# A change to a kernel

A Trainium2 kernel in raw Bass. Each change is traced through the code before it is run; then its result is given, and at the end why.

## The inputs

From the reference program:

~~~python
kernel_name = 'mk_adaln_ffn_d1_seqx_r8_30df48'
_drawn_inputs = setup_inputs
def setup_inputs(seed: int=0):
    np.random.seed(seed)
    _w = jnp.asarray
    def _rec_inputs():
        import jax
        import jax.numpy as jnp
        _rk = jax.random.key(seed)
        x = -7.109e-05 + 0.9999 * jax.random.normal(jax.random.fold_in(_rk, 1), (8, 128, 512), jnp.float32)
        _lenS = 128 - jax.random.randint(jax.random.fold_in(_rk, 7), (8,), 0, max(1, 128 // 4) + 1, jnp.int32)
        _lenS2 = 128 - jax.random.randint(jax.random.fold_in(_rk, 8), (8,), 0, max(1, 128 // 4) + 1, jnp.int32)
        itok_B_0_15 = jax.random.randint(jax.random.fold_in(_rk, 11), (8,), 0, 16, jnp.int32)
        return (x, itok_B_0_15)
    x, itok_B_0_15 = _rec_inputs()
    def _L0_cond_setup():
        import jax, jax.numpy as jnp
        import numpy as np
        SCALING = 16.0 / 16
        key = jax.random.key(seed)
        k1, k2, k3, k4, k5 = jax.random.split(key, 5)
        B, S, D_IN, D_OUT, R, N_ADPT = (8, 256, 512, 512, 16, 16)
        x = jax.random.normal(k1, (B, S, D_IN), dtype=jnp.float32)
        adapter_indices = jax.random.randint(k2, (B,), 0, N_ADPT, dtype=jnp.int32)
        W = jax.random.normal(k3, (D_IN, D_OUT), dtype=jnp.float32) * 0.02
        lora_A = jax.random.normal(k4, (N_ADPT, D_IN, R), dtype=jnp.float32) * 0.02
        lora_B = jax.random.normal(k5, (N_ADPT, R, D_OUT), dtype=jnp.float32) * 0.02
        return {'x': x, 'adapter_indices': adapter_indices, 'W': W, 'lora_A': lora_A, 'lora_B': lora_B}
    _L0_cond_all = _L0_cond_setup()
    _L0_cond_in = {k: v for k, v in _L0_cond_all.items() if k in ('W', 'lora_A', 'lora_B')}
    del _L0_cond_all
    def _L0_ffn_setup():
        import jax, jax.numpy as jnp
        import numpy as np
        BATCH, TOK, DIM, OUT = (4, 256, 512, 512)
        E, R, TOP_K = (8, 16, 2)
        SCALING = 16.0 / R
        key = jax.random.key(seed)
        ks = jax.random.split(key, 6)
        return {'x': jax.random.normal(ks[0], (BATCH, TOK, DIM), dtype=jnp.float32), 'W_base': jax.random.normal(ks[1], (OUT, DIM), dtype=jnp.float32) / np.sqrt(DIM), 'b_base': jax.random.normal(ks[2], (OUT,), dtype=jnp.float32) * 0.01, 'W_gate': jax.random.normal(ks[3], (E, DIM), dtype=jnp.float32) * 0.01, 'A': jax.random.normal(ks[4], (E, R, DIM), dtype=jnp.float32) / np.sqrt(DIM), 'B': jax.random.normal(ks[5], (OUT, OUT // OUT * R * 0 + R), dtype=jnp.float32)[None].repeat(E, 0) * 0.0 + jax.random.normal(ks[5], (E, OUT, R), dtype=jnp.float32) * 0.02}
    _L0_ffn_all = _L0_ffn_setup()
    _L0_ffn_in = {k: v for k, v in _L0_ffn_all.items() if k in ('W_base', 'b_base', 'W_gate', 'A', 'B')}
    del _L0_ffn_all
    return {'x': x, 'itok_B_0_15': itok_B_0_15, 'L0_cond_W': _L0_cond_in['W'], 'L0_cond_lora_A': _L0_cond_in['lora_A'], 'L0_cond_lora_B': _L0_cond_in['lora_B'], 'L0_ffn_W_base': _L0_ffn_in['W_base'], 'L0_ffn_b_base': _L0_ffn_in['b_base'], 'L0_ffn_W_gate': _L0_ffn_in['W_gate'], 'L0_ffn_A': _L0_ffn_in['A'], 'L0_ffn_B': _L0_ffn_in['B']}
def setup_inputs(seed=0):
    import zlib
    import numpy as np
    out = dict(_drawn_inputs(seed))
    spreads = {}
    factors = {'L0_ffn_b_base': 6.242, 'L0_ffn_W_gate': 7.537}
    for name, (base, spread) in spreads.items():
        noise = np.random.default_rng([zlib.crc32(name.encode()), seed]).standard_normal(out[name].shape)
        drawn = base * np.exp(spread * noise) if base else spread * noise
        out[name] = jnp.asarray(drawn.astype(out[name].dtype))
    for name, factor in factors.items():
        out[name] = (out[name] * factor).astype(out[name].dtype)
    return out
~~~

## The kernel

This version passes the check below.

~~~python
from contextlib import ExitStack
import concourse.bass as bass
from concourse import mybir
F32 = mybir.dt.float32
F32R = mybir.dt.float32r
U32 = mybir.dt.uint32
ALU = mybir.AluOpType
ACT = mybir.ActivationFunctionType
P = 128
NT = 8
D = 512
KC = D // P
R = 16
NA = 16
E = 8
ER = E * R
GH = E + ER
WIDE = GH + D
HALF = D // 2
LEFT = GH + HALF
OWN = R + LEFT
TOP = 2
PAIRS = NT // 2
Q = 64
ONES = 3 * R
ROWS = ONES + 2
COLS = Q + ROWS
FIRST = D - P
WARM_UPS = 24
X_EARLY = 4
DMA = 16
def adaln_ffn_kernel(nc, x_t, itok, fold_in, lora, ffn_b, bias, out):
    ctx = ExitStack()
    with ctx:
        def sb(name, shape, dt=F32):
            return ctx.enter_context(nc.sbuf_tensor(name, shape, dt))
        def sem(name):
            return ctx.enter_context(nc.semaphore(name))
        w_raw = sb("w_raw", [P, KC, D + WIDE])
        lora_raw = sb("lora_raw", [P, NT, 2 * KC * R])
        x_raw = sb("x_raw", [P, NT, KC, P])
        ffn_b_raw = sb("ffn_b_raw", [P, D])
        bias_raw = sb("bias_raw", [1, D])
        wt_hi = sb("wt_hi", [P, KC, D], F32R)
        wt_lo = sb("wt_lo", [P, KC, D], F32R)
        wg_hi = sb("wg_hi", [P, KC, WIDE], F32R)
        wg_lo = sb("wg_lo", [P, KC, WIDE], F32R)
        lb_hi = sb("lb_hi", [P, KC, 2, PAIRS, R], F32R)
        lb_lo = sb("lb_lo", [P, KC, 2, PAIRS, R], F32R)
        x_hi = sb("x_hi", [P, NT, KC, P], F32R)
        x_lo = sb("x_lo", [P, NT, KC, P], F32R)
        ffn_b_hi = sb("ffn_b_hi", [P, D], F32R)
        ffn_b_lo = sb("ffn_b_lo", [P, D], F32R)
        bias_hi = sb("bias_hi", [1, D], F32R)
        bias_lo = sb("bias_lo", [1, D], F32R)
        cl_hi = sb("cl_hi", [P, KC, OWN + R], F32R)
        cl_lo = sb("cl_lo", [P, KC, OWN + R], F32R)
        cr_hi = sb("cr_hi", [P, KC, HALF], F32R)
        cr_lo = sb("cr_lo", [P, KC, HALF], F32R)
        bw_hi = sb("bw_hi", [P, WIDE], F32R)
        bw_lo = sb("bw_lo", [P, WIDE], F32R)
        bw_rows = sb("bw_rows", [P, PAIRS, WIDE], F32R)
        xa_rows = sb("xa_rows", [P, 2, P])
        xa_t = sb("xa_t", [P, 2, P], F32R)
        top_val = sb("top_val", [P, 2, 8])
        top_idx = sb("top_idx", [P, 2, 8], U32)
        top_diff = sb("top_diff", [P, 2, TOP])
        top_exp = sb("top_exp", [P, 2, TOP])
        top_sum = sb("top_sum", [P, 2, 1])
        top_rcp = sb("top_rcp", [P, 2, 1])
        onehot = sb("onehot", [P, 2, TOP, E])
        weighted = sb("weighted", [P, 2, TOP, E])
        route = sb("route", [P, 2, E])
        hw = sb("hw", [P, 2, ER])
        hw_hi = sb("hw_hi", [P, 2, P], F32R)
        hw_lo = sb("hw_lo", [P, 2, P], F32R)
        y_out = sb("y_out", [P, NT, D])
        table_warm = sb("table_warm", [P, 1])
        ident = sb("ident", [P, P])
        expert_id = sb("expert_id", [P, E])
        bank = [ctx.enter_context(nc.psum_tensor(f"bank{i}", [P, 512], F32)) for i in range(8)]
        left_bank = bank[0:3] + bank[7:8]
        right_bank = bank[4:6]
        t1_bank, t2_bank = bank[3], bank[6]
        bwl_bank, bwr_bank = bank[6], bank[7]
        w_first_loaded = sem("w_first_loaded")
        wa_loaded = [sem(f"wa_loaded{m}") for m in range(KC)]
        wb_loaded = [sem(f"wb_loaded{m}") for m in range(KC)]
        x_loaded = [sem(f"x_loaded{t}") for t in range(NT)]
        lora_loaded, ffn_b_loaded, bias_loaded = sem("lora_loaded"), sem("ffn_b_loaded"), sem("bias_loaded")
        ident_zero, ident_ready, const_ready, pads_ready = (
            sem("ident_zero"), sem("ident_ready"), sem("const_ready"), sem("pads_ready"))
        w_hi_done, w_lo_done = sem("w_hi_done"), sem("w_lo_done")
        gh0_hi_done, gh0_lo_done = sem("gh0_hi_done"), sem("gh0_lo_done")
        lb_hi_done, lb_lo_done = sem("lb_hi_done"), sem("lb_lo_done")
        x_hi_done, x_lo_done = sem("x_hi_done"), sem("x_lo_done")
        ffn_b_hi_done, ffn_b_lo_done = sem("ffn_b_hi_done"), sem("ffn_b_lo_done")
        bias_hi_done, bias_lo_done = sem("bias_hi_done"), sem("bias_lo_done")
        cl_summed, cl_plus_i, cl_hi_done, cl_lo_done = sem("cl_summed"), sem("cl_plus_i"), sem("cl_hi_done"), sem("cl_lo_done")
        cr_summed, cr_plus_i, cr_hi_done, cr_lo_done = sem("cr_summed"), sem("cr_plus_i"), sem("cr_hi_done"), sem("cr_lo_done")
        bw_summed, bw_hi_done, bw_lo_done = sem("bw_summed"), sem("bw_hi_done"), sem("bw_lo_done")
        last_right_copied = sem("last_right_copied")
        bw_loaded = [sem(f"bw_loaded{q}") for q in range(PAIRS)]
        bias_rows_loaded = sem("bias_rows_loaded")
        la_hi_done, la_lo_done = sem("la_hi_done"), sem("la_lo_done")
        left_done, xa_hi_done, xa_done, t1_done, xa_t_done = (
            sem("left_done"), sem("xa_hi_done"), sem("xa_done"), sem("t1_done"), sem("xa_t_done"))
        lg_done, lz_done, gate_step, diff_done, exp_done, hw_done = (
            sem("lg_done"), sem("lz_done"), sem("gate_step"), sem("diff_done"), sem("exp_done"), sem("hw_done"))
        t2_done, hw_hi_done, hw_lo_done = sem("t2_done"), sem("hw_hi_done"), sem("hw_lo_done")
        zl_done, zr_done, yl_done, yr_done, out_stored = (
            sem("zl_done"), sem("zr_done"), sem("yl_done"), sem("yr_done"), sem("out_stored"))
        def raw_wt(m):
            return w_raw[:, m, 0:D]
        def raw_gh(m):
            return w_raw[:, m, D:D + GH]
        def wg_cols(m):
            return slice(GH, WIDE) if m == 0 else slice(0, WIDE)
        def raw_wg(m):
            return w_raw[:, m, D:][:, wg_cols(m)]
        def lb(t, h):
            return t[:, :, h]
        def raw_lb(h):
            return lora_raw[:, :, KC * R:].rearrange("p (q h) (c r) -> p h c q r", h=2, c=KC)[:, h]
        def raw_la(t):
            return lora_raw[:, t, 0:KC * R].rearrange("p (c r) -> p c r", c=KC)
        def own_rows(t):
            return slice(t % 2 * Q, t % 2 * Q + ROWS)
        def own_cols(t):
            return slice(0, OWN) if t % 2 == 0 else slice(R, R + OWN)
        def a_cols(t):
            return slice(0, R) if t % 2 == 0 else slice(OWN, OWN + R)
        def left(t):
            return left_bank[t % 4]
        def right(t):
            return right_bank[t % 2][:, 0:HALF]
        def fold_right(i):
            return bank[4 + i // 2][:, i % 2 * HALF:(i % 2 + 1) * HALF]
        GATE = slice(R, R + E)
        H = slice(R + E, R + GH)
        OUT_LEFT = slice(R + GH, OWN)
        LORA_LEFT = slice(R, OWN)
        block = ctx.enter_context(nc.Block())
        @block.sync
        def _(sp):
            sp.dma_start(w_raw[:, 0, FIRST:D + GH], fold_in[0, :, FIRST:D + GH]).then_inc(w_first_loaded, DMA)
            sp.dma_start(w_raw[:, 0, 0:FIRST], fold_in[0, :, 0:FIRST]).then_inc(wa_loaded[0], DMA)
            sp.dma_start(w_raw[:, 0, D + GH:], fold_in[0, :, D + GH:]).then_inc(wb_loaded[0], DMA)
            for m in range(1, KC):
                sp.dma_start(w_raw[:, m, 0:D + GH], fold_in[m, :, 0:D + GH]).then_inc(wa_loaded[m], DMA)
                sp.dma_start(w_raw[:, m, D + GH:], fold_in[m, :, D + GH:]).then_inc(wb_loaded[m], DMA)
            def load_x(t):
                sp.dma_start(x_raw[:, t], x_t[t]).then_inc(x_loaded[t], DMA)
            load_x(0)
            load_x(1)
            sp.dma_start(ffn_b_raw[:], ffn_b).then_inc(ffn_b_loaded, DMA)
            sp.dma_start(bias_raw[:], bias).then_inc(bias_loaded, DMA)
            sp.wait_ge(lora_loaded, NT * DMA)
            for t in range(2, NT):
                load_x(t)
            def spread(part, n, q, loaded):
                for h in range(2):
                    sp.dma_start(bw_rows[h * Q + n * R:h * Q + (n + 1) * R, q, :].bitcast(F32),
                                 part[h * Q + q * R:h * Q + (q + 1) * R, :].bitcast(F32)).then_inc(loaded, DMA)
            sp.wait_ge(pads_ready, 2)
            sp.wait_ge(bw_hi_done, 2)
            spread(bw_hi, 0, 0, bw_loaded[0])
            spread(bw_hi, 2, 0, bw_loaded[0])
            sp.wait_ge(bw_lo_done, 2)
            spread(bw_lo, 1, 0, bw_loaded[0])
            for q in range(1, PAIRS):
                spread(bw_hi, 0, q, bw_loaded[q])
                spread(bw_hi, 2, q, bw_loaded[q])
                spread(bw_lo, 1, q, bw_loaded[q])
            for t in range(NT - 1):
                sp.wait_ge(yl_done, t + 1)
                sp.wait_ge(yr_done, t + 1)
                sp.dma_start(out[t], y_out[:, t]).then_inc(out_stored, DMA)
            sp.wait_ge(last_right_copied, 1)
            sp.dma_start(out[NT - 1, :, HALF:], y_out[:, NT - 1, HALF:]).then_inc(out_stored, DMA)
            sp.wait_ge(out_stored, (NT + 1) * DMA)
        @block.gpsimd
        def _(pool):
            _, adapters = nc.values_load_multi_w_load_instructions(
                itok[0:1, :], engines=[mybir.EngineType.Pool], min_val=0, max_val=NA - 1)
            for b in range(NT):
                pool.dma_start(lora_raw[:, b, :], lora[bass.ds(adapters[b], 1), :, :].rearrange("a p c -> (a p) c")).then_inc(lora_loaded, DMA)
            nc.gpsimd.memset(ident[:], 0.0).then_inc(ident_zero, 1)
            pool.wait_ge(ident_zero, 1)
            nc.gpsimd.affine_select(out=ident[:], in_=ident[:], compare_op=ALU.not_equal, fill=1.0, base=0,
                                    pattern=[[-1, P]], channel_multiplier=1).then_inc(ident_ready, 1)
            nc.gpsimd.iota(expert_id[:], pattern=[[1, E]], base=0, channel_multiplier=0,
                           allow_small_or_imprecise_dtypes=True).then_inc(const_ready, 1)
            nc.gpsimd.memset(xa_rows[:], 0.0).then_inc(const_ready, 1)
            pool.wait_ge(const_ready, 2)
            for h in range(2):
                nc.gpsimd.memset(xa_rows[:, :, h * Q + ONES:h * Q + ROWS], 1.0).then_inc(const_ready, 1)
            pool.wait_ge(const_ready, 4)
            for h in range(2):
                nc.gpsimd.memset(bw_rows[h * Q + Q // 2:(h + 1) * Q, :, 0:GH].bitcast(F32), 0.0).then_inc(pads_ready, 1)
            pool.wait_ge(pads_ready, 2)
            pool.wait_ge(bias_loaded, DMA)
            nc.gpsimd.tensor_copy(bias_hi[:], bias_raw[:]).then_inc(bias_hi_done, 1)
            pool.wait_ge(bias_hi_done, 1)
            nc.gpsimd.tensor_tensor(bias_lo[:], bias_raw[:], bias_hi[:].bitcast(F32), ALU.subtract).then_inc(bias_lo_done, 1)
            pool.wait_ge(bias_lo_done, 1)
            for h in range(2):
                for n, part in enumerate((bias_hi, bias_lo)):
                    row = h * Q + ONES + n
                    pool.dma_start(bw_rows[row:row + 1, :, GH:].bitcast(F32),
                                   part[:].bitcast(F32).unsqueeze(1).broadcast_to([1, PAIRS, D])).then_inc(bias_rows_loaded, DMA)
            pool.wait_ge(lora_loaded, NT * DMA)
            for t in range(NT):
                if t >= 2:
                    pool.wait_ge(left_done, t - 1)
                nc.gpsimd.tensor_copy(cl_hi[:, :, a_cols(t)], raw_la(t)).then_inc(la_hi_done, 1)
                pool.wait_ge(la_hi_done, t + 1)
                nc.gpsimd.tensor_tensor(cl_lo[:, :, a_cols(t)], raw_la(t), cl_hi[:, :, a_cols(t)].bitcast(F32),
                                        ALU.subtract).then_inc(la_lo_done, 1)
                pool.wait_ge(la_lo_done, t + 1)
        @block.scalar
        def _(act):
            nc.scalar.activation(table_warm[:], nc.const_aps.tensor(0.0, [P, 1], F32), ACT.Exp)
            act.wait_ge(w_first_loaded, DMA)
            for m in range(KC):
                act.wait_ge(wa_loaded[m], DMA)
                nc.scalar.copy(wt_hi[:, m, :], raw_wt(m)).then_inc(w_hi_done, 1)
                act.wait_ge(wb_loaded[m], DMA)
                nc.scalar.copy(wg_hi[:, m, wg_cols(m)], raw_wg(m)).then_inc(w_hi_done, 1)
            nc.scalar.copy(wg_hi[:, 0, 0:GH], raw_gh(0)).then_inc(gh0_hi_done, 1)
            def split_x(t):
                act.wait_ge(x_loaded[t], DMA)
                nc.scalar.copy(x_hi[:, t], x_raw[:, t]).then_inc(x_hi_done, 1)
            split_x(0)
            split_x(1)
            act.wait_ge(lora_loaded, NT * DMA)
            for h in range(2):
                nc.scalar.copy(lb(lb_hi, h), raw_lb(h)).then_inc(lb_hi_done, 1)
            act.wait_ge(ffn_b_loaded, DMA)
            nc.scalar.copy(ffn_b_hi[:], ffn_b_raw[:]).then_inc(ffn_b_hi_done, 1)
            for i in range(KC):
                act.wait_ge(cl_summed, i + 1)
                if i < 2:
                    act.wait_ge(cl_plus_i, i + 1)
                nc.scalar.copy(cl_hi[:, i, LORA_LEFT], bank[i][:, 0:LEFT]).then_inc(cl_hi_done, 1)
            for n in range(2):
                act.wait_ge(cr_summed, n + 1)
                if n == 1:
                    act.wait_ge(cr_plus_i, 1)
                nc.scalar.copy(cr_hi[:, 2 * n:2 * n + 2, :].rearrange("p c n -> p (c n)"), bank[4 + n][:]).then_inc(cr_hi_done, 1)
            split_x(2)
            act.wait_ge(bw_summed, 1)
            nc.scalar.copy(bw_hi[:, 0:LEFT], bwl_bank[:, 0:LEFT]).then_inc(bw_hi_done, 1)
            nc.scalar.copy(bw_hi[:, LEFT:], bwr_bank[:, 0:HALF]).then_inc(bw_hi_done, 1)
            split_x(3)
            def copy_xa_t(q):
                act.wait_ge(t1_done, q + 1)
                if q >= 2:
                    act.wait_ge(lz_done, q - 1)
                nc.scalar.copy(xa_t[0:COLS, q % 2, :], t1_bank[0:COLS, 0:P]).then_inc(xa_t_done, 1)
            def exp_top(t):
                act.wait_ge(diff_done, t + 1)
                nc.scalar.activation(top_exp[:, t % 2], top_diff[:, t % 2], ACT.Exp,
                                     accum_out=top_sum[:, t % 2]).then_inc(exp_done, 1)
            def split_hw(t):
                act.wait_ge(t2_done, t + 1)
                if t >= 2:
                    act.wait_ge(zr_done, t - 1)
                nc.scalar.copy(hw_hi[:, t % 2, :], t2_bank[:, 0:P]).then_inc(hw_hi_done, 1)
            def copy_left(t):
                act.wait_ge(zl_done, t + 1)
                nc.scalar.copy(y_out[:, t, 0:HALF], left(t)[:, OUT_LEFT]).then_inc(yl_done, 1)
            def copy_right(t):
                act.wait_ge(zr_done, t + 1)
                nc.scalar.copy(y_out[:, t, HALF:], right(t)).then_inc(yr_done, 1)
            for q in range(PAIRS):
                t = 2 * q
                copy_xa_t(q)
                if q >= 1:
                    copy_left(t - 2)
                exp_top(t)
                if q >= 1:
                    copy_right(t - 2)
                    copy_left(t - 1)
                    copy_right(t - 1)
                exp_top(t + 1)
                if t + X_EARLY < NT:
                    split_x(t + X_EARLY)
                split_hw(t)
                if t + X_EARLY < NT:
                    split_x(t + X_EARLY + 1)
                split_hw(t + 1)
            copy_left(NT - 2)
            copy_right(NT - 2)
            copy_left(NT - 1)
            act.wait_ge(yl_done, NT)
            act.dma_start(out[NT - 1, :, 0:HALF], y_out[:, NT - 1, 0:HALF]).then_inc(out_stored, DMA)
        @block.vector
        def _(dve):
            def lo(out, raw, hi, done):
                nc.vector.tensor_tensor(out, raw, hi.bitcast(F32), ALU.subtract).then_inc(done, 1)
            for m in range(KC):
                dve.wait_ge(w_hi_done, 2 * m + 1)
                lo(wt_lo[:, m, :], raw_wt(m), wt_hi[:, m, :], w_lo_done)
                dve.wait_ge(w_hi_done, 2 * m + 2)
                lo(wg_lo[:, m, wg_cols(m)], raw_wg(m), wg_hi[:, m, wg_cols(m)], w_lo_done)
            dve.wait_ge(gh0_hi_done, 1)
            lo(wg_lo[:, 0, 0:GH], raw_gh(0), wg_hi[:, 0, 0:GH], gh0_lo_done)
            def split_x(t):
                dve.wait_ge(x_hi_done, t + 1)
                lo(x_lo[:, t], x_raw[:, t], x_hi[:, t], x_lo_done)
            split_x(0)
            split_x(1)
            for h in range(2):
                dve.wait_ge(lb_hi_done, h + 1)
                lo(lb(lb_lo, h), raw_lb(h), lb(lb_hi, h), lb_lo_done)
            dve.wait_ge(ffn_b_hi_done, 1)
            lo(ffn_b_lo[:], ffn_b_raw[:], ffn_b_hi[:], ffn_b_lo_done)
            def split_left(i):
                dve.wait_ge(cl_hi_done, i + 1)
                lo(cl_lo[:, i, LORA_LEFT], bank[i][:, 0:LEFT], cl_hi[:, i, LORA_LEFT], cl_lo_done)
            def split_right(n):
                dve.wait_ge(cr_hi_done, n + 1)
                lo(cr_lo[:, 2 * n:2 * n + 2, :].rearrange("p c n -> p (c n)"), bank[4 + n][:],
                   cr_hi[:, 2 * n:2 * n + 2, :].rearrange("p c n -> p (c n)"), cr_lo_done)
            dve.wait_ge(ident_ready, 1)
            for i in range(2):
                dve.wait_ge(cl_summed, i + 1)
                diag = bank[i][:, GH + i * P:GH + (i + 1) * P]
                nc.vector.tensor_tensor(diag, diag, ident[:], ALU.add).then_inc(cl_plus_i, 1)
            for i in range(KC):
                split_left(i)
            dve.wait_ge(cr_summed, 2)
            for n in range(2):
                diag = bank[5][:, n * (HALF + P):n * (HALF + P) + P]
                add = nc.vector.tensor_tensor(diag, diag, ident[:], ALU.add)
            add.then_inc(cr_plus_i, 1)
            for n in range(2):
                split_right(n)
            split_x(2)
            dve.wait_ge(bw_hi_done, 1)
            lo(bw_lo[:, 0:LEFT], bwl_bank[:, 0:LEFT], bw_hi[:, 0:LEFT], bw_lo_done)
            dve.wait_ge(bw_hi_done, 2)
            lo(bw_lo[:, LEFT:], bwr_bank[:, 0:HALF], bw_hi[:, LEFT:], bw_lo_done)
            split_x(3)
            steps = [0]
            def step(instruction):
                instruction.then_inc(gate_step, 1)
                steps[0] += 1
                dve.wait_ge(gate_step, steps[0])
            def split_xa(t):
                q = t // 2
                dve.wait_ge(left_done, t + 1)
                if q >= 2:
                    dve.wait_ge(t1_done, q - 1)
                xa = left(t)[:, a_cols(t)].unsqueeze(1).broadcast_to([P, 2, R])
                at = t % 2 * Q
                rows = xa_rows[:, q % 2, at:at + ONES].rearrange("p (n r) -> p n r", n=3)
                nc.vector.tensor_copy(rows[:, 0:2, :].bitcast(F32R), xa).then_inc(xa_hi_done, 1)
                dve.wait_ge(xa_hi_done, t + 1)
                nc.vector.tensor_tensor(rows[:, 2, :].bitcast(F32R), xa[:, 0, :], rows[:, 0, :], ALU.subtract).then_inc(xa_done, 1)
            def split_hw(t):
                dve.wait_ge(hw_hi_done, t + 1)
                if t >= 2:
                    dve.wait_ge(zr_done, t - 1)
                lo(hw_lo[:, t % 2, :], t2_bank[:, 0:P], hw_hi[:, t % 2, :], hw_lo_done)
            def gate(t):
                n = t % 2
                logits = left(t)[:, GATE]
                h = left(t)[:, H].rearrange("p (e r) -> p e r", e=E)
                dve.wait_ge(lg_done, t // 2 + 1)
                step(nc.vector.max(top_val[:, n], logits))
                nc.vector.tensor_scalar(top_diff[:, n], top_val[:, n, 0:TOP], top_val[:, n, 0:1], None,
                                        ALU.subtract).then_inc(diff_done, 1)
                step(nc.vector.max_index(top_idx[:, n], top_val[:, n], logits))
                step(nc.vector.tensor_tensor(onehot[:, n], expert_id[:].unsqueeze(1).broadcast_to([P, TOP, E]),
                                             top_idx[:, n, 0:TOP].unsqueeze(2).broadcast_to([P, TOP, E]), ALU.is_equal))
                dve.wait_ge(exp_done, t + 1)
                nc.vector.reciprocal(top_rcp[:, n], top_sum[:, n])
                step(nc.vector.tensor_tensor(weighted[:, n], onehot[:, n],
                                             top_exp[:, n].unsqueeze(2).broadcast_to([P, TOP, E]), ALU.mult))
                step(nc.vector.tensor_tensor(route[:, n], weighted[:, n, 0, :], weighted[:, n, 1, :], ALU.add))
                if t >= 2:
                    dve.wait_ge(t2_done, t - 1)
                nc.vector.scalar_tensor_tensor(out=hw[:, n].rearrange("p (e r) -> p e r", e=E), in0=h,
                                               scalar=top_rcp[:, n], in1=route[:, n].unsqueeze(2).broadcast_to([P, E, R]),
                                               op0=ALU.mult, op1=ALU.mult).then_inc(hw_done, 1)
            dve.wait_ge(const_ready, 4)
            split_xa(0)
            split_xa(1)
            for t in range(0, NT, 2):
                gate(t)
                gate(t + 1)
                if t + 2 < NT:
                    split_xa(t + 2)
                split_hw(t)
                if t + X_EARLY < NT:
                    split_x(t + X_EARLY)
                if t + 2 < NT:
                    split_xa(t + 3)
                split_hw(t + 1)
                if t + X_EARLY < NT:
                    split_x(t + X_EARLY + 1)
            dve.wait_ge(zr_done, NT)
            nc.vector.tensor_copy(y_out[:, NT - 1, HALF:], right(NT - 1)).then_inc(last_right_copied, 1)
        @block.tensor
        def _(pe):
            def product(out, a_hi, a_lo, b_hi, b_lo, first, last):
                nc.tensor.matmul(out, a_hi, b_hi, start=first, stop=False, skip_group_check=True)
                nc.tensor.matmul(out, a_hi, b_lo, start=False, stop=False, skip_group_check=True)
                return nc.tensor.matmul(out, a_lo, b_hi, start=False, stop=last, skip_group_check=True)
            def fold_pass(m, w, wg):
                cols = slice(GH, LEFT) if m == 0 else slice(0, LEFT)
                for i in range(KC):
                    rows = slice(i * P, (i + 1) * P)
                    nc.tensor.matmul(bank[i][:, cols], w[:, m, rows], wg[:, m, cols],
                                     start=False, stop=False, skip_group_check=True)
                    nc.tensor.matmul(fold_right(i), w[:, m, rows], wg[:, m, LEFT:],
                                     start=(m == 0 and w is wt_hi and wg is wg_hi and i % 2 == 0), stop=False, skip_group_check=True)
            def Left(t, chunks):
                pe.wait_ge(x_lo_done, t + 1)
                pe.wait_ge(la_lo_done, t + 1)
                if t >= 4:
                    pe.wait_ge(yl_done, t - 3)
                for c in chunks:
                    if t == 0:
                        pe.wait_ge(cl_lo_done, c + 1)
                    mm = product(left(t)[:, own_cols(t)], x_hi[:, t, c, :], x_lo[:, t, c, :],
                                 cl_hi[:, c, own_cols(t)], cl_lo[:, c, own_cols(t)], c == 0, False)
                if chunks[-1] == KC - 1:
                    mm.then_inc(left_done, 1)
            def Right(t, chunks):
                if t >= 2 and chunks[0] == 0:
                    pe.wait_ge(yr_done, t - 1)
                for c in chunks:
                    if t == 0:
                        pe.wait_ge(cr_lo_done, c // 2 + 1)
                    product(right(t), x_hi[:, t, c, :], x_lo[:, t, c, :], cr_hi[:, c, :], cr_lo[:, c, :], c == 0, False)
            def T1(q):
                pe.wait_ge(xa_done, 2 * q + 2)
                if q == 0:
                    pe.wait_ge(ident_ready, 1)
                    pe.wait_ge(const_ready, 4)
                if q >= 1:
                    pe.wait_ge(xa_t_done, q)
                nc.tensor.transpose(t1_bank[0:COLS, 0:P], xa_rows[:, q % 2, 0:COLS], ident[:]).then_inc(t1_done, 1)
            def Lora_left(q):
                pe.wait_ge(xa_t_done, q + 1)
                if q == 0:
                    pe.wait_ge(pads_ready, 2)
                    pe.wait_ge(bias_rows_loaded, 4 * DMA)
                pe.wait_ge(bw_loaded[q], 6 * DMA)
                for t in (2 * q, 2 * q + 1):
                    rows = own_rows(t)
                    mm = nc.tensor.matmul(left(t)[:, LORA_LEFT], xa_t[rows, q % 2, :], bw_rows[rows, q, 0:LEFT],
                                          start=False, stop=False, skip_group_check=True)
                mm.then_inc(lg_done, 1)
            def Lora_right(q):
                for t in (2 * q, 2 * q + 1):
                    rows = own_rows(t)
                    mm = nc.tensor.matmul(right(t), xa_t[rows, q % 2, :], bw_rows[rows, q, LEFT:],
                                          start=False, stop=False, skip_group_check=True)
                mm.then_inc(lz_done, 1)
            def T2(t):
                pe.wait_ge(hw_done, t + 1)
                if t == 0:
                    pe.wait_ge(bw_lo_done, 2)
                if t >= 1:
                    pe.wait_ge(hw_lo_done, t)
                nc.tensor.transpose(t2_bank[:, 0:P], hw[:, t % 2, :], ident[:]).then_inc(t2_done, 1)
            def Delta(t):
                if t == 0:
                    pe.wait_ge(ffn_b_lo_done, 1)
                pe.wait_ge(hw_lo_done, t + 1)
                product(left(t)[:, OUT_LEFT], hw_hi[:, t % 2, :], hw_lo[:, t % 2, :], ffn_b_hi[:, 0:HALF], ffn_b_lo[:, 0:HALF],
                        False, True).then_inc(zl_done, 1)
                product(right(t), hw_hi[:, t % 2, :], hw_lo[:, t % 2, :], ffn_b_hi[:, HALF:], ffn_b_lo[:, HALF:],
                        False, True).then_inc(zr_done, 1)
            def Last_delta():
                t = NT - 1
                halves = ((left(t)[:, OUT_LEFT], slice(0, HALF), zl_done), (right(t), slice(HALF, D), zr_done))
                pe.wait_ge(hw_hi_done, t + 1)
                for z, cols, _ in halves:
                    nc.tensor.matmul(z, hw_hi[:, t % 2, :], ffn_b_hi[:, cols], start=False, stop=False, skip_group_check=True)
                    nc.tensor.matmul(z, hw_hi[:, t % 2, :], ffn_b_lo[:, cols], start=False, stop=False, skip_group_check=True)
                pe.wait_ge(hw_lo_done, t + 1)
                for z, cols, done in halves:
                    nc.tensor.matmul(z, hw_lo[:, t % 2, :], ffn_b_hi[:, cols], start=False, stop=True, skip_group_check=True).then_inc(done, 1)
            ones = nc.const_aps.tensor(1.0, [P, P], mybir.dt.bfloat16)
            for _ in range(WARM_UPS):
                nc.tensor.matmul(bwr_bank[:, 0:P], ones, ones, start=True, stop=True)
            pe.wait_ge(w_first_loaded, DMA)
            for i in (3, 0, 1, 2):
                if i == 0:
                    pe.wait_ge(wa_loaded[0], DMA)
                nc.tensor.matmul(bank[i][:, 0:GH], w_raw[:, 0, i * P:(i + 1) * P], raw_gh(0),
                                 start=True, stop=False, skip_group_check=True)
            for m in range(KC - 1):
                pe.wait_ge(w_hi_done, 2 * m + 2)
                fold_pass(m, wt_hi, wg_hi)
                pe.wait_ge(w_lo_done, 2 * m + 1)
                fold_pass(m, wt_lo, wg_hi)
                pe.wait_ge(w_lo_done, 2 * m + 2)
                fold_pass(m, wt_hi, wg_lo)
            m = KC - 1
            pe.wait_ge(w_lo_done, 2 * KC)
            for i in range(KC):
                rows = slice(i * P, (i + 1) * P)
                product(bank[i][:, 0:LEFT], wt_hi[:, m, rows], wt_lo[:, m, rows], wg_hi[:, m, 0:LEFT], wg_lo[:, m, 0:LEFT],
                        False, True).then_inc(cl_summed, 1)
            for i in range(KC):
                rows = slice(i * P, (i + 1) * P)
                mm = product(fold_right(i), wt_hi[:, m, rows], wt_lo[:, m, rows], wg_hi[:, m, LEFT:], wg_lo[:, m, LEFT:],
                             False, True)
                if i % 2 == 1:
                    mm.then_inc(cr_summed, 1)
            pe.wait_ge(lb_lo_done, 2)
            pe.wait_ge(gh0_lo_done, 1)
            for m in range(KC):
                b_hi, b_lo = lb_hi[:, m].rearrange("p h q r -> p (h q r)"), lb_lo[:, m].rearrange("p h q r -> p (h q r)")
                product(bwl_bank[:, 0:LEFT], b_hi, b_lo, wg_hi[:, m, 0:LEFT], wg_lo[:, m, 0:LEFT], m == 0, m == KC - 1)
                mm = product(bwr_bank[:, 0:HALF], b_hi, b_lo, wg_hi[:, m, LEFT:], wg_lo[:, m, LEFT:], m == 0, m == KC - 1)
            mm.then_inc(bw_summed, 1)
            ALL = (0, 1, 2, 3)
            Left(0, ALL)
            Left(1, ALL)
            Right(0, ALL)
            T1(0)
            Right(1, ALL)
            Lora_left(0)
            Lora_right(0)
            Left(2, ALL)
            T2(0)
            Left(3, ALL)
            T2(1)
            Delta(0)
            T1(1)
            Delta(1)
            Lora_left(1)
            Left(4, ALL)
            T2(2)
            Left(5, ALL)
            T2(3)
            for q in range(2, PAIRS):
                t = 2 * q
                Right(t - 2, ALL)
                T1(q)
                Right(t - 1, ALL)
                Lora_left(q)
                Lora_right(q - 1)
                Delta(t - 2)
                Delta(t - 1)
                if t + 2 < NT:
                    Left(t + 2, ALL)
                    T2(t)
                    Left(t + 3, ALL)
                    T2(t + 1)
            t = NT - 2
            Right(t, ALL)
            T2(t)
            Right(t + 1, (0, 1))
            T2(t + 1)
            Right(t + 1, (2, 3))
            Lora_right(PAIRS - 1)
            Delta(t)
            Last_delta()
def kernel(x, itok_B_0_15, L0_cond_W, L0_cond_lora_A, L0_cond_lora_B, L0_ffn_W_base, L0_ffn_b_base,
           L0_ffn_W_gate, L0_ffn_A, L0_ffn_B):
    import numpy as np
    import concourse.bacc as bacc
    from concourse.bass_utils import run_bass_kernel_spmd
    a = np.asarray
    def chunked(w):
        return a(w).reshape(KC, P, -1)
    fold_in = np.concatenate([chunked(a(L0_cond_W).T), chunked(a(L0_ffn_W_gate).T),
                              chunked(a(L0_ffn_A).reshape(ER, D).T), chunked(a(L0_ffn_W_base).T)], axis=2)
    lora_a = a(L0_cond_lora_A).reshape(NA, KC, P, R).transpose(0, 2, 1, 3).reshape(NA, P, KC * R)
    lora_b = a(L0_cond_lora_B).transpose(0, 2, 1).reshape(NA, KC, P, R).transpose(0, 2, 1, 3).reshape(NA, P, KC * R)
    arrays = {
        "x_t": a(x).reshape(NT, P, KC, P).transpose(0, 3, 2, 1),
        "itok": a(itok_B_0_15).reshape(1, NT),
        "fold_in": fold_in,
        "lora": np.concatenate([lora_a, lora_b], axis=2),
        "ffn_b": a(L0_ffn_B).transpose(0, 2, 1).reshape(ER, D),
        "bias": a(L0_ffn_b_base).reshape(1, D),
    }
    arrays = {name: np.ascontiguousarray(v) for name, v in arrays.items()}
    nc = bacc.Bacc("TRN2", target_bir_lowering=False, num_devices=1)
    args = [nc.dram_tensor(name, v.shape, mybir.dt.from_np(v.dtype), kind="ExternalInput").ap()
            for name, v in arrays.items()]
    out = nc.dram_tensor("out", (NT, P, D), F32, kind="ExternalOutput").ap()
    adaln_ffn_kernel(nc, *args, out)
    result = run_bass_kernel_spmd(nc, [arrays], core_ids=[0])
    return result.results[0]["out"]
~~~

## The check

Each version is built for the chip and then run in the instruction-level simulator with its race detector on. The run must end, and the outputs must be finite and agree with the reference within bounds. A version can fail by a data race, a semaphore race, a deadlock, NaN or inf, wrong values, a read of memory that it has not written, or a refusal by the build. The simulator fills memory that was never written with NaN and refuses most reads of bytes that still belong to an earlier tile.

## Change 1, to the kernel above

~~~diff
--- before.py
+++ after.py
@@ -59,7 +59,7 @@
         cr_lo = sb("cr_lo", [P, KC, HALF], F32R)
         bw_hi = sb("bw_hi", [P, WIDE], F32R)
         bw_lo = sb("bw_lo", [P, WIDE], F32R)
-        bw_rows = sb("bw_rows", [P, PAIRS, WIDE], F32R)
+        bw_rows = sb("bw_rows", [P, 2, PAIRS, WIDE], F32R)
         xa_rows = sb("xa_rows", [P, 2, P])
         xa_t = sb("xa_t", [P, 2, P], F32R)
         top_val = sb("top_val", [P, 2, 8])
@@ -88,8 +88,8 @@
         wb_loaded = [sem(f"wb_loaded{m}") for m in range(KC)]
         x_loaded = [sem(f"x_loaded{t}") for t in range(NT)]
         lora_loaded, ffn_b_loaded, bias_loaded = sem("lora_loaded"), sem("ffn_b_loaded"), sem("bias_loaded")
-        ident_zero, ident_ready, const_ready, pads_ready = (
-            sem("ident_zero"), sem("ident_ready"), sem("const_ready"), sem("pads_ready"))
+        ident_zero, ident_ready, const_ready = (
+            sem("ident_zero"), sem("ident_ready"), sem("const_ready"))
         w_hi_done, w_lo_done = sem("w_hi_done"), sem("w_lo_done")
         gh0_hi_done, gh0_lo_done = sem("gh0_hi_done"), sem("gh0_lo_done")
         lb_hi_done, lb_lo_done = sem("lb_hi_done"), sem("lb_lo_done")
@@ -100,6 +100,7 @@
         cr_summed, cr_plus_i, cr_hi_done, cr_lo_done = sem("cr_summed"), sem("cr_plus_i"), sem("cr_hi_done"), sem("cr_lo_done")
         bw_summed, bw_hi_done, bw_lo_done = sem("bw_summed"), sem("bw_hi_done"), sem("bw_lo_done")
         last_right_copied = sem("last_right_copied")
+        even_zeros, odd_zeros = sem("even_zeros"), sem("odd_zeros")
         bw_loaded = [sem(f"bw_loaded{q}") for q in range(PAIRS)]
         bias_rows_loaded = sem("bias_rows_loaded")
         la_hi_done, la_lo_done = sem("la_hi_done"), sem("la_lo_done")
@@ -124,8 +125,6 @@
             return lora_raw[:, :, KC * R:].rearrange("p (q h) (c r) -> p h c q r", h=2, c=KC)[:, h]
         def raw_la(t):
             return lora_raw[:, t, 0:KC * R].rearrange("p (c r) -> p c r", c=KC)
-        def own_rows(t):
-            return slice(t % 2 * Q, t % 2 * Q + ROWS)
         def own_cols(t):
             return slice(0, OWN) if t % 2 == 0 else slice(R, R + OWN)
         def a_cols(t):
@@ -160,9 +159,10 @@
                 load_x(t)
             def spread(part, n, q, loaded):
                 for h in range(2):
-                    sp.dma_start(bw_rows[h * Q + n * R:h * Q + (n + 1) * R, q, :].bitcast(F32),
+                    sp.dma_start(bw_rows[h * Q + n * R:h * Q + (n + 1) * R, h, q, :].bitcast(F32),
                                  part[h * Q + q * R:h * Q + (q + 1) * R, :].bitcast(F32)).then_inc(loaded, DMA)
-            sp.wait_ge(pads_ready, 2)
+            sp.wait_ge(even_zeros, 1)
+            sp.wait_ge(odd_zeros, 1)
             sp.wait_ge(bw_hi_done, 2)
             spread(bw_hi, 0, 0, bw_loaded[0])
             spread(bw_hi, 2, 0, bw_loaded[0])
@@ -196,9 +196,9 @@
             for h in range(2):
                 nc.gpsimd.memset(xa_rows[:, :, h * Q + ONES:h * Q + ROWS], 1.0).then_inc(const_ready, 1)
             pool.wait_ge(const_ready, 4)
-            for h in range(2):
-                nc.gpsimd.memset(bw_rows[h * Q + Q // 2:(h + 1) * Q, :, 0:GH].bitcast(F32), 0.0).then_inc(pads_ready, 1)
-            pool.wait_ge(pads_ready, 2)
+            nc.gpsimd.memset(bw_rows[:, 1].bitcast(F32), 0.0).then_inc(odd_zeros, 1)
+            pool.wait_ge(odd_zeros, 1)
+            pool.wait_ge(even_zeros, 1)
             pool.wait_ge(bias_loaded, DMA)
             nc.gpsimd.tensor_copy(bias_hi[:], bias_raw[:]).then_inc(bias_hi_done, 1)
             pool.wait_ge(bias_hi_done, 1)
@@ -207,7 +207,7 @@
             for h in range(2):
                 for n, part in enumerate((bias_hi, bias_lo)):
                     row = h * Q + ONES + n
-                    pool.dma_start(bw_rows[row:row + 1, :, GH:].bitcast(F32),
+                    pool.dma_start(bw_rows[row:row + 1, h, :, GH:].bitcast(F32),
                                    part[:].bitcast(F32).unsqueeze(1).broadcast_to([1, PAIRS, D])).then_inc(bias_rows_loaded, DMA)
             pool.wait_ge(lora_loaded, NT * DMA)
             for t in range(NT):
@@ -297,6 +297,7 @@
             act.dma_start(out[NT - 1, :, 0:HALF], y_out[:, NT - 1, 0:HALF]).then_inc(out_stored, DMA)
         @block.vector
         def _(dve):
+            nc.vector.memset(bw_rows[:, 0].bitcast(F32), 0.0).then_inc(even_zeros, 1)
             def lo(out, raw, hi, done):
                 nc.vector.tensor_tensor(out, raw, hi.bitcast(F32), ALU.subtract).then_inc(done, 1)
             for m in range(KC):
@@ -447,18 +448,17 @@
             def Lora_left(q):
                 pe.wait_ge(xa_t_done, q + 1)
                 if q == 0:
-                    pe.wait_ge(pads_ready, 2)
+                    pe.wait_ge(even_zeros, 1)
+                    pe.wait_ge(odd_zeros, 1)
                     pe.wait_ge(bias_rows_loaded, 4 * DMA)
                 pe.wait_ge(bw_loaded[q], 6 * DMA)
                 for t in (2 * q, 2 * q + 1):
-                    rows = own_rows(t)
-                    mm = nc.tensor.matmul(left(t)[:, LORA_LEFT], xa_t[rows, q % 2, :], bw_rows[rows, q, 0:LEFT],
+                    mm = nc.tensor.matmul(left(t)[:, LORA_LEFT], xa_t[0:COLS, q % 2, :], bw_rows[0:COLS, t % 2, q, 0:LEFT],
                                           start=False, stop=False, skip_group_check=True)
                 mm.then_inc(lg_done, 1)
             def Lora_right(q):
                 for t in (2 * q, 2 * q + 1):
-                    rows = own_rows(t)
-                    mm = nc.tensor.matmul(right(t), xa_t[rows, q % 2, :], bw_rows[rows, q, LEFT:],
+                    mm = nc.tensor.matmul(right(t), xa_t[0:COLS, q % 2, :], bw_rows[0:COLS, t % 2, q, LEFT:],
                                           start=False, stop=False, skip_group_check=True)
                 mm.then_inc(lz_done, 1)
             def T2(t):
~~~

### Trace

1. The hunks in order.
   - `bw_rows` becomes `[P, 2, PAIRS, WIDE]`, F32R.
   - `pads_ready` goes; `even_zeros` and `odd_zeros` come.
   - `own_rows` goes.
   - `spread` writes index `h` of the new dimension, and SP waits for both zero semaphores.
   - GpSimd clears `bw_rows[:, 1]`, then waits for both zero semaphores.
   - The bias-row DMAs write index `h`.
   - VectorE begins with a memset of `bw_rows[:, 0]`.
   - `Lora_left` waits for both zero semaphores. It and `Lora_right` take rows `0:COLS` of `xa_t` and of `bw_rows[.., t % 2, q, ..]`.

2. Space. Constants: GH = 136, WIDE = 648, LEFT = 392, OWN = 408. `bw_rows` grows from 4*648*4 = 10368 bytes to 20736 bytes per partition. The large rest comes to:
   - `w_raw` 18560, `lora_raw` 4096, `x_raw` 16384, raw `ffn_b` and `bias` 4096: 43136 in all.
   - `wt` 16384, `wg` 20736, `lb` 4096, `x_hi/lo` 32768: running 117120.
   - `ffn_b` and `bias` splits 8192, `cl` 13568, `cr` 8192, `bw_hi/lo` 5184: running 152256.
   - `bw_rows` 20736, `xa_rows` and `xa_t` 2048, the `hw` tensors 3072, `y_out` 16384, and about 1 KiB of small tensors: about 195500.

   The Trainium skill's SBUF page puts the usable room near 208 KiB, which is 212992 bytes. About 17 KiB stays free. The semaphore count rises by one, from well under a hundred.

3. Names. Do any uses of `pads_ready` or `own_rows` remain? The old uses of `pads_ready` were in `sync`, twice in `gpsimd`, and in `Lora_left`; all four are replaced. `own_rows(t)` stood only in the two Lora functions. `ROWS` is still needed by `COLS` and the memset of ones. Nothing dangles.

4. Are the widened stationary rows written? COLS = 64 + 50 = 114. `copy_xa_t` writes `xa_t[0:COLS, q % 2, :]` from `t1_bank[0:COLS, 0:P]`, and `T1` transposes `xa_rows[:, q % 2, 0:COLS]`. Of the source columns, 0..47 come from `split_xa` of the even tile, 48..49 are ones, 50..63 come from `memset(xa_rows[:], 0.0)`, 64..111 come from the odd tile, and 112..113 are ones. `T1(0)` waits for `const_ready` 4 and `xa_done` 2. Rows 50..63, which no Lora matmul read before, are therefore finite zeros for both slots.

5. Are the widened moving rows written? Even half: the VectorE memset covers 128 partitions by 4*648 elements. `spread` with h = 0 writes rows 0..15 (n=0, hi), 32..47 (n=2, hi) and 16..31 (n=1, lo). Bias goes to rows 48 and 49, columns 136..647. Rows 50..113 stay zero. Odd half: GpSimd clears it whole, `spread` with h = 1 writes rows 64..111, and bias goes to 112 and 113. Rows 0..63 stay zero. Bias rows keep zeros in columns 0..135. No NaN fill remains in what the PE reads, so no zero meets a NaN in the product.

6. Values by hand for t = 0. The first 50 rows give hi*hi, hi*lo, lo*hi and the two bias rows as before. Rows 64..113 of `xa_t` hold tile 1's projection and ones, but they meet zeros in `bw_rows[:, 0]`. For t = 1, rows 0..49 meet zeros in half 1. For t = 5, q = 2 and the half is 1; `spread` took `part[64+32:64+48]`, which is order (h q r) with h = 1, q = 2, or adapter batch 2q+h = 5. For t = 7, `part[112:128]` is batch 7. A question is whether the ones of the other tile would add the bias twice: they meet rows 112..113 of half 0, which are zero, so they do not.

7. Can a memset land after the data? SP waits `even_zeros` 1 and `odd_zeros` 1 before the first `spread`; later spreads follow on SP's sequencer, so they are issued after both clears completed. The GpSimd bias DMAs also come after `pool.wait_ge(odd_zeros, 1)` and `pool.wait_ge(even_zeros, 1)`. The bias rows 48, 49, 112, 113 do not overlap any spread row, so these DMAs need no order between them.

8. PE reads. `Lora_left(0)` waits for both zeros, for `bias_rows_loaded` at 64 (four DMAs, no other incrementer), and for `bw_loaded[q]` at 96 (three spreads of two DMAs each). Every wait asks for the full total. `Lora_left(3)` gets `bw_loaded[3]` and keeps the earlier waits by PE order. `Lora_right(q)` follows `Lora_left(q)` on every q: 0 directly, 1 after `Lora_left(2)`, 3 after `Lora_left(3)` at the tail.

9. Slot reuse of `xa_t`. The even matmul now also reads rows 64..113, so is the release still late enough? `copy_xa_t(2)` waits for `lz_done` 1, which fires on the second matmul of `Lora_right(0)`. The PE completes matmuls in program order, so all four readers of slot 0 are done. `copy_xa_t(3)` with `lz_done` 2 does the same for slot 1. Nothing else writes `xa_t`.

10. Semaphore form. Each zero semaphore has one increment of 1 and waits for 1 on SP, GpSimd and the PE; no second increment can meet such a wait and nothing clears it.

11. Deadlock. The VectorE memset is the first VectorE instruction and waits for nothing. The GpSimd memset follows `const_ready` 4, which GpSimd alone supplies. Thus neither clear depends on SP, ACT or the PE, and no cycle forms with SP's new waits.

12. Legality. Both memsets start at partition 0 and write SBUF through an F32 view. The matmuls contract over 114 partitions from partition 0 on both operands, where they formerly started at 0 or 64. The moving widths are 392 and 256 columns, and outputs `left(t)[:, 16:408]` and `right(t)` each stay in one bank. DMA shapes match: `[16, 648]` to `[16, 648]`, and `[1, 4, 512]` to the broadcast `[1, PAIRS, D]`. Each steps partitions only through dim 0.

13. Neighbours. After the new VectorE memset the next instruction writes `wt_lo`, unrelated bytes. GpSimd's next instruction after its clear waits for it. PSUM flags and banks are untouched, and `lg_done` still sits on the second left matmul, after the first in order.

14. Weighing. No fault was met. The riskiest new access is the read of the whole 114-row range of `bw_rows`, including rows outside the tile's own band. The full clears on VectorE and GpSimd supply them, and `pe.wait_ge(even_zeros, 1)` with `pe.wait_ge(odd_zeros, 1)` closes the order. The small remaining doubt lies in builder rules that the code does not show. The forecast is a pass.

Verdict before the run: it passes the check (chance of passing: 94 in 100).

### Result

The version passed the check. It also gave the right result on a Trainium2 chip.

## Why change 1 passed

A near version failed with a data race:

~~~text
RaceCondition: Serialization hazard (Pool instruction with Q7 core 0 writing SBUF partitions 64-79 then Pool instruction with Q7 core 4 writing SBUF partitions 64-79): the earlier instruction is Pool instruction #32 and engine Pool is only synchronized with Pool instructions through #31 when the current instruction issues; two Q7 cores both reading, or both writing, the same 16 SBUF partitions at the same time can corrupt data and hang the Pool engine (seen on trn2 hardware). Make the Pool engine wait for the earlier instruction's completion before it issues the current one.
Earlier instruction:
[cut]
~~~

From that version to this one (the hunks that bear on the fault; 4 others are left out):

~~~diff
--- before.py
+++ after.py
@@ -196,7 +197,7 @@
                 nc.gpsimd.memset(xa_rows[:, :, h * Q + ONES:h * Q + ROWS], 1.0).then_inc(const_ready, 1)
             pool.wait_ge(const_ready, 4)
-            for h in range(2):
-                nc.gpsimd.memset(bw_rows[h * Q + Q // 2:(h + 1) * Q, h, :, 0:GH].bitcast(F32), 0.0).then_inc(pads_ready, 1)
-            pool.wait_ge(pads_ready, 2)
+            nc.gpsimd.memset(bw_rows[:, 1].bitcast(F32), 0.0).then_inc(odd_zeros, 1)
+            pool.wait_ge(odd_zeros, 1)
+            pool.wait_ge(even_zeros, 1)
             pool.wait_ge(bias_loaded, DMA)
             nc.gpsimd.tensor_copy(bias_hi[:], bias_raw[:]).then_inc(bias_hi_done, 1)
@@ -211,7 +212,4 @@
             pool.wait_ge(lora_loaded, NT * DMA)
             for t in range(NT):
-                if t == 2:
-                    for h in range(2):
-                        nc.gpsimd.memset(bw_rows[(1 - h) * Q:(2 - h) * Q, h].bitcast(F32), 0.0).then_inc(others_zero, 1)
                 if t >= 2:
                     pool.wait_ge(left_done, t - 1)
@@ -300,4 +298,5 @@
         @block.vector
         def _(dve):
+            nc.vector.memset(bw_rows[:, 0].bitcast(F32), 0.0).then_inc(even_zeros, 1)
             def lo(out, raw, hi, done):
                 nc.vector.tensor_tensor(out, raw, hi.bitcast(F32), ALU.subtract).then_inc(done, 1)
~~~

The change most easily breaks in how GpSimd clears the doubled `bw_rows`. Here one memset, `bw_rows[:, 1]`, starts at partition 0 and spans all 128. Core k thus writes 16k to 16k+15, as in the later GpSimd compute, whose operands also start at 0. `pool.wait_ge(odd_zeros, 1)` follows at once. VectorE clears `bw_rows[:, 0]`.

The near version cleared the other halves at `t == 2` with `bw_rows[(1 - h) * Q:(2 - h) * Q, h]`. For h = 0 the operand starts at partition 64, so core 0 writes 64-79, as the message says of #32. By the message, GpSimd had not waited for that memset when the second instruction issued. The h = 1 memset that follows covers only partitions 0-63, so the second instruction is the `cl_hi` `tensor_copy` for t = 2, which starts at 0 and whose core 4 writes 64-79. The only wait between the two is `pool.wait_ge(left_done, t - 1)`, on a PE semaphore. The bytes differ, but the partitions are the same.

The deciding rule follows the message: two cores must not write the same 16 partitions unless a Pool wait or an explicit drain covers the earlier instruction's completion. The original kernel also had memsets starting at 32 and 96; `pool.wait_ge(const_ready, 4)` before them and `pool.wait_ge(pads_ready, 2)` after them protected it. The passing version also ran correctly on the chip.

The trace in hindsight. The forecast was right. Steps 4 to 8 decided it for the data: the widened 114 rows are written and every reader waits for the clears. Recounted, the SBUF sum of about 195500 bytes, the waits of 64 and 96 and batches 5 and 7 all hold. Steps 7 and 13 quote or note the GpSimd wait after its clear, and step 12 notes the start at partition 0, but no step asks which Q7 cores write which partitions, the risk that the near version met. The pass settles the doubt in step 14 about builder rules for these operands.

To carry over. When a GpSimd memset is added or moved and its operand starts at a partition other than its neighbours', map the cores from each start partition and look for a GpSimd wait on the earlier instruction's completion, even if the two write different tensors.
